# A change to a kernel

A Trainium2 kernel in raw Bass. Each change is traced through the code before it is run; then its result is given, and at the end why.

## The inputs

The reference program's inputs, by name, type and shape:

~~~text
L0_attn_x: float32 [16, 256, 128]
L0_attn_w_qkv: float32 [128, 384]
L0_attn_w_out: float32 [128, 128]
L0_attn_b_out: float32 [128]
L0_attn_proj: float32 [16, 8, 32]
L0_ffn_router_w: float32 [8, 128]
L0_ffn_router_b: float32 [8]
L0_ffn_temperature: float32 [1]
L0_ffn_wg: float32 [8, 128, 256]
L0_ffn_wp: float32 [8, 128, 256]
L0_ffn_wo: float32 [8, 256, 128]
~~~

## The kernel

This version passes the check below. Parts that the changes do not touch are left out, as marked.

~~~python
from contextlib import ExitStack
import concourse.bass as bass
from concourse import mybir
F32 = mybir.dt.float32
F32R = mybir.dt.float32r
I32 = mybir.dt.int32
ALU = mybir.AluOpType
ACT = mybir.ActivationFunctionType
AX_X = mybir.AxisListType.X
P = 128
LN_EPS = 1e-5
DEN_EPS = 1e-6
GATE_EPS = 1e-8
SINKHORN_ITERS = 3
SQRT_TABLE = "sqrt_and_others"
EXP_LN_TABLE = "natural_log_exp_and_others"
def build_program(nc, x, wqT, wkT, wv, w_out, b_out, proj, router_wT, router_b, temperature, w_expert, out):
    D = wv.shape[0]
    NT = x.shape[1] // D
    NB = NT // 2
    HEADS, F = 16, proj.shape[1]
    HD = D // HEADS
    E = router_wT.shape[1]
    FF = w_expert.shape[2] // 3
    FC = FF // P
    FEAT = HEADS * F
    CH = FEAT // P
    HC = HEADS // CH
    VC = HC * HD
    AUG = VC + HC
    TOPK = 2
    ST = 256
    SLOT_TILES = (NT * P * TOPK - E) // ST + E
    LOOP = 6
    GROUP = 4
    NG = NT // GROUP
    BY_ACT = 2
    LOOP_FROM = 2
    LINKS = 8
    EARLY = 14
    FLIGHT = 4
    PER_TWO = 10
    LEAD = 1
    YR = 16
    DX = D + 16
    USED = D + 2
    SPARE = SLOT_TILES * ST
    TOKENS = NT * P
    slots_x = nc.dram_tensor("slots_x", [SLOT_TILES * ST, DX], F32, kind="Internal").ap()
    rows_y = nc.dram_tensor("rows_y", [SLOT_TILES * ST + TOPK * TOKENS, D], F32, kind="Internal").ap()
    with ExitStack() as ctx:
        def sb(name, shape, dt=F32):
            return ctx.enter_context(nc.sbuf_tensor(name, shape, dt))
        def sem(name):
            return ctx.enter_context(nc.semaphore(name))
        ident = sb("ident", [P, P])
        ones = sb("ones", [P, P])
        earlier = sb("earlier", [P, P])
        earlier_r, ones_r = sb("earlier_r", [P, P], F32R), sb("ones_r", [P, P], F32R)
        head_of_row = sb("head_of_row", [P, HEADS])
# ... lines 61 to 66 left out
        gap = sb("gap", [P, 2 * SLOT_TILES])
        acc = sb("acc", [P, NT, D])
        xn = sb("xn", [P, NT, DX])
        v_aug = sb("v_aug", [P, NT, CH * AUG])
        wqT_sb, wkT_sb, wv_sb, w_out_sb = (sb(n, [P, D]) for n in ("wqT_sb", "wkT_sb", "wv_sb", "w_out_sb"))
# ... lines 72 to 95 left out
        W = NT * E
# ... lines 97 to 102 left out
        gate_sum, gate_inv, best_rank = (sb(n, [P, NT]) for n in ("gate_sum", "gate_inv", "best_rank"))
        top = [sb(f"top{k}", [P, NT]) for k in range(TOPK)]
        chosen = [sb(f"chosen{k}", [P, W]) for k in range(TOPK)]
        is_best, ranked = (sb(n, [P, W]) for n in ("is_best", "ranked"))
        mask = sb("mask", [P, W], F32R)
        top_sum, top_inv = sb("top_sum", [P, NT]), sb("top_inv", [P, NT])
        second_weight = sb("second_weight", [P, NT])
        prefix, start = (sb(n, [P, E, NT]) for n in ("prefix", "start"))
        position, picked = sb("position", [P, W]), [sb(f"picked{k}", [P, W]) for k in range(TOPK)]
# ... lines 112 to 128 left out
        bank = [ctx.enter_context(nc.psum_tensor(f"bank{i}", [P, 512], F32)) for i in range(8)]
        V_BANK, Z_BANK, QT_BANK, KV_BANK, ROUTE_BANK = 0, 1, 5, 6, 7
        ND = CH * AUG
# ... lines 132 to 140 left out
        xnT_ready, xnT_copied, scores_ready, base_added = (
            sem(n) for n in ("xnT_ready", "xnT_copied", "scores_ready", "base_added"))
# ... lines 143 to 150 left out
        attT_ready, attT_copied, proj_ready, acc_added = (
            sem(n) for n in ("attT_ready", "attT_copied", "proj_ready", "acc_added"))
# ... lines 153 to 161 left out
        scattered = [sem(f"scattered{i}") for i in range(FLIGHT)]
# ... lines 163 to 165 left out
        meta_set, weights_set, bias_added = sem("meta_set"), sem("weights_set"), sem("bias_added")
# ... lines 167 to 171 left out
        added_by_pool, added_by_dve = sem("added_by_pool"), sem("added_by_dve")
        out_stored = sem("out_stored")
        N_FEATURE_WEIGHTS, N_WEIGHTS = 3, 5
        def routing_tile(j):
            return (j % 2) * NB + j // 2
        def by_tile(t):
            return t[:, :].rearrange("p (i e) -> p i e", e=E)
        def by_expert(t):
            return t[:, :].rearrange("p (e i) -> p i e", e=E)
        def wide(t, n):
            return t[:, :].unsqueeze(2).broadcast_to([P, t.shape[1], n])
        def over_tiles(t, n):
            return t[:, :].unsqueeze(1).broadcast_to([P, n, t.shape[1]])
        def xnT(j):
            return v_aug[:, j, 0:P]
        def xnT_group(g):
            return v_aug[:, g * GROUP:(g + 1) * GROUP, 0:P]
        def v_group(g):
            return v_aug[:, g * GROUP:(g + 1) * GROUP, :].rearrange("p j (c a) -> p (j c) a", a=AUG)
        def by_token_tile(t):
            return t.rearrange("p (j d) -> p j d", d=P)
        def v_bank(g):
            return bank[(KV_BANK, V_BANK)[g % 2]]
        def qT_bank(h, route):
            return QT_BANK if h == 0 or route else ROUTE_BANK
        def late(v, n):
            return not isinstance(v, int) or v >= n
        def attend_early(engine, step, ahead_of_last=None):
            step(-1, -1, 1, back=False, tail=False, route=True)
            step(0, 0, 0, tail=False, route=True)
            for b in range(1, EARLY):
                if b == EARLY - 1 and ahead_of_last:
                    ahead_of_last()
                step(b, b // 2, b % 2)
        def attend_late(step):
            for b in range(EARLY, NB + 1):
                step(b, b // 2, b % 2, front=b + 1 < NB, back=b < NB)
        def ahead(n, q, r):
            return LOOP * q + r + n, q + (r + n) // LOOP, (r + n) % LOOP
        def y_tile(r, t):
            return xn[:, 2 * (r % YR) + t, 0:D]
        def y_plane(k, g):
            whole = (xn, w_tile)[k][:, :, :].rearrange("p j d -> p (j d)")
            return whole[:, g * GROUP * D:(g + 1) * GROUP * D]
        def in_token_order(t, col):
            return t[:, :, col].rearrange("p (n two) -> p two n", two=2)
        def in_routing_order(t):
            return t[:, :].rearrange("p (two n) -> p two n", two=2)
        def store_group(engine, g, added, before):
            engine.wait_ge(added, TOPK * (before + 1))
            cols = slice(g * GROUP * D, (g + 1) * GROUP * D)
            engine.dma_start(out[:, cols], acc[:, g * GROUP:(g + 1) * GROUP, :].rearrange("p j d -> p (j d)"))\
                .then_inc(out_stored, 16)
        def combine(engine, k, g, added, before):
            engine.wait_ge(plane_landed[k][g], 16)
            if k == 1:
                engine.wait_ge(added, TOPK * before + 1)
            tiles = acc[:, g * GROUP:(g + 1) * GROUP, :].rearrange("p j d -> p (j d)")
            engine.tensor_tensor(tiles, y_plane(k, g), tiles, ALU.add).then_inc(added, 1)
        def exists(k):
            return not isinstance(k, int) or k < SLOT_TILES
        def experts(engine, step):
            for k in range(LOOP):
                step(k // LOOP, k % LOOP)
            last = (SLOT_TILES - LOOP + 1) // LOOP
            with engine.Fori(1, last) as q:
                for r in range(LOOP):
                    step(q, r)
            for k in range(LOOP * last, SLOT_TILES):
                step(k // LOOP, k % LOOP)
        block = ctx.enter_context(nc.Block())
        @block.sync
        def _(sp):
            for g in range(NG):
                cols = slice(g * GROUP * D, (g + 1) * GROUP * D)
                sp.dma_start(acc[:, g * GROUP:(g + 1) * GROUP, :].rearrange("p j d -> p (j d)"),
                             x[:, cols]).then_inc(x_landed[g], 16)
            for dst, src in ((wv_sb[:, :], wv), (w_out_sb[:, :], w_out), (b_out_sb[:, :], b_out.broadcast_to([P, D])),
                             (router_b_sb[:, :], router_b.broadcast_to([P, E])),
                             (temp_sb[:, :], temperature.broadcast_to([P, 1]))):
                sp.dma_start(dst, src).then_inc(weights_landed, 16)
            sp.wait_ge(zeros_set, 1)
            ZR = ST * SLOT_TILES // P
            for r in range(0, ZR, 2):
                rows = slots_x.rearrange("(p r) d -> p (r d)", p=P)
                sp.dma_start(rows[:, r * DX:(r + 2) * DX], zeros).then_inc(zeros_landed, 16)
            expert_reg = sp.alloc_register("expert_reg")
            xs = slots_x.rearrange("(k t p) d -> k p t d", t=2, p=P)
            def load_rows(k, q, r):
                if late(k, LOOP):
                    sp.wait_ge(y_copied, k - LOOP + 1)
                sp.dma_start(x_tile[r][:, :, :],
                             xs[bass.ds(k, 1), :, :, 0:USED].rearrange("a p t d -> (a p) t d"))\
                    .then_inc(rows_landed[r], 16)
            def load_weights(k, q, r):
                sp.reg_load(expert_reg, expert_i[0:1, bass.ds(k, 1)])
                e = bass.ds(sp.snap(expert_reg, min_val=0, max_val=E - 1), 1)
                if late(k, LOOP):
                    sp.wait_ge(y_ready, k - LOOP + 1)
                sp.dma_start(w_tile[:, r, :], w_expert[e, :, :].rearrange("a p n -> (a p) n"))\
                    .then_inc(w_landed[r], 16)
            def expert_step(q, r):
                weights, rows = ahead(LOOP - 1, q, r), ahead(4, q, r)
                if exists(weights[0]) and late(weights[0], LOOP):
                    load_weights(*weights)
                if exists(rows[0]):
                    load_rows(*rows)
            sp.wait_ge(zeros_landed, 16 * (ST * SLOT_TILES // P // 2))
            sp.wait_ge(experts_ready, 1)
            for k in range(LOOP):
                load_weights(*ahead(k, 0, 0))
            for i in range(FLIGHT):
                sp.wait_ge(scattered[i], 16 * NT * TOPK // FLIGHT)
            for k in range(4):
                load_rows(*ahead(k, 0, 0))
            experts(sp, expert_step)
            for n in range(YR):
                r = (SLOT_TILES + n) % YR
                sp.wait_ge(y_sent[r], 2 * 16 * len(range(r, SLOT_TILES, YR)))
            planes = rows_y[SPARE:SPARE + TOPK * TOKENS, :].rearrange("(k p j) d -> k p (j d)", k=TOPK, p=P)
            for n in range(NG // 2):
                for g in (n, NG // 2 + n):
                    for k in range(TOPK):
                        sp.dma_start(y_plane(k, g), planes[k, :, g * GROUP * D:(g + 1) * GROUP * D])\
                            .then_inc(plane_landed[k][g], 16)
            for g in range(NG // 2):
                store_group(sp, g, added_by_pool, g)
            sp.wait_ge(out_stored, 16 * NG)
        @block.gpsimd
        def _(pool):
            def row_after(k):
                pool.iota(xn[:, :, D], pattern=[[1, NT]], base=SPARE + k * TOKENS, channel_multiplier=NT,
                          allow_small_or_imprecise_dtypes=True).then_inc(meta_set, 1)
            pool.memset(head_of_row[:, :], 1.0).then_inc(head_set, 1)
            pool.memset(eps_tile[:, :], LN_EPS).then_inc(consts_set, 1)
            pool.memset(ones[:, :], 1.0).then_inc(consts_set, 1)
            pool.wait_ge(head_set, 1)
            pool.affine_select(out=head_of_row[:, :], in_=head_of_row[:, :], compare_op=ALU.is_ge, fill=0.0, base=0,
                               pattern=[[-HD, HEADS]], channel_multiplier=1).then_inc(head_set, 1)
            pool.memset(zeros, 0.0).then_inc(zeros_set, 1)
            pool.wait_ge(head_set, 2)
            pool.affine_select(out=head_of_row[:, :], in_=head_of_row[:, :], compare_op=ALU.is_ge, fill=0.0,
                               base=HD - 1, pattern=[[HD, HEADS]], channel_multiplier=-1).then_inc(head_set, 1)
            pool.memset(ident[:, :], 0.0).then_inc(zeros_set, 1)
            pool.memset(xn[:, :, D:DX], 0.0).then_inc(zeros_set, 1)
            pool.memset(earlier[:, :], 1.0).then_inc(zeros_set, 1)
            pool.memset(scan_keep[:, :, :], 1.0).then_inc(zeros_set, 1)
            pool.wait_ge(zeros_set, 5)
            pool.affine_select(out=ident[:, :], in_=ident[:, :], compare_op=ALU.not_equal, fill=1.0, base=0,
                               pattern=[[-1, P]], channel_multiplier=1).then_inc(ident_set, 1)
            pool.affine_select(out=earlier[:, :], in_=earlier[:, :], compare_op=ALU.is_ge, fill=0.0, base=-1,
                               pattern=[[1, P]], channel_multiplier=-1).then_inc(consts_set, 1)
            pool.wait_ge(consts_set, 3)
            pool.tensor_copy(earlier_r[:, :], earlier[:, :]).then_inc(consts_set, 1)
            pool.tensor_copy(ones_r[:, :], ones[:, :]).then_inc(consts_set, 1)
            row_after(0)
            pool.iota(spare_row[:, :], pattern=[[P, 2 * SLOT_TILES]], base=0, channel_multiplier=1,
                      allow_small_or_imprecise_dtypes=True).then_inc(consts_set, 1)
            pool.memset(scan_keep[:, :, 0:1], 0.0).then_inc(consts_set, 1)
            pool.iota(rank_of_expert[:, :], pattern=[[-1, E]], base=E, channel_multiplier=0,
                      allow_small_or_imprecise_dtypes=True).then_inc(consts_set, 1)
            pool.iota(tile_number[:, :, :], pattern=[[ST, SLOT_TILES], [0, E]], base=0, channel_multiplier=0,
                      allow_small_or_imprecise_dtypes=True).then_inc(consts_set, 1)
            for g in range(NG):
                pool.wait_ge(rstd_done, g + 1)
                for t in range(GROUP - BY_ACT):
                    j = g * GROUP + t
                    ins = pool.tensor_scalar(xn[:, j, 0:D], acc[:, j, :], moments[:, j, 0:1], rstd[:, j:j + 1],
                                             ALU.subtract, ALU.mult)
                ins.then_inc(xn_by_pool, 1)
            for g in range(NG):
                cols = slice(g * GROUP * P, (g + 1) * GROUP * P)
                pool.wait_ge(xnT_copied, g + 1)
                pool.tensor_copy(by_token_tile(xnT_high[:, cols]), xnT_group(g)).then_inc(xnT_rounded, 1)
# ... lines 346 to 348 left out
                    .then_inc(xnT_split, 1)
            def set_ones(g):
                pool.wait_ge(v_ready, g + 1)
                pool.wait_ge(xnT_split, g + 1)
                pool.memset(v_group(g)[:, :, VC:AUG], 1.0).then_inc(ones_set, 1)
            def half_tile(n):
                return n // 2, slice(n % 2 * D // 2, (n % 2 + 1) * D // 2)
            def add_xn(n):
                j, cols = half_tile(n)
                pool.tensor_tensor(acc[:, j, cols], acc[:, j, cols], xn[:, j, cols], ALU.add).then_inc(base_added, 1)
            def add_bias(g):
                tiles = acc[:, g * GROUP:(g + 1) * GROUP, :]
                pool.tensor_tensor(tiles, tiles, over_tiles(b_out_sb, GROUP), ALU.add).then_inc(bias_added, 1)
            pool.wait_ge(weights_landed, 16 * N_WEIGHTS)
            pool.wait_ge(xn_by_pool, NG)
            pool.wait_ge(xn_by_act, NG)
            for g in range(NG - 2):
                set_ones(g)
                add_bias(g)
            pool.wait_ge(gates_exped, 1)
            parts = by_tile(gate_exp)
            for n in range(3):
                half, to = E >> (n + 1), (gate_half, gate_quarter, gate_sum)[n]
                if n >= 1:
                    pool.wait_ge(gates_summed, n)
                to = to[:, :].rearrange("p (i e) -> p i e", e=half)
                pool.tensor_tensor(to, parts[:, :, 0:half], parts[:, :, half:2 * half], ALU.add).then_inc(gates_summed, 1)
                parts = to
            pool.wait_ge(gates_summed, 3)
            pool.tensor_scalar(gate_sum[:, :], gate_sum[:, :], GATE_EPS, None, ALU.add).then_inc(gates_summed, 1)
            for g in range(NG - 2, NG):
                set_ones(g)
            pool.wait_ge(zeros_landed, 16 * (ST * SLOT_TILES // P // 2))
            pool.wait_ge(weights_set, TOPK)
            for k in range(TOPK):
                pool.wait_ge(slots_ready, k + 1)
                pool.wait_ge(bias_added, NG - 2)
                if k == 1:
                    pool.wait_ge(base_added, NT)
                    for i in range(FLIGHT):
                        pool.wait_ge(scattered[i], 16 * NT // FLIGHT)
                    for g in range(NG - 2, NG):
                        add_bias(g)
                    row_after(1)
                    pool.tensor_copy(in_token_order(xn, D + 1), in_routing_order(second_weight)).then_inc(meta_set, 1)
                    pool.wait_ge(meta_set, 3)
                for j in range(NT):
                    i = routing_tile(j)
                    n = k * NT + j
                    if n >= FLIGHT:
                        pool.wait_ge(scattered[n % FLIGHT], 16 * (n // FLIGHT))
                    pool.wait_ge(z_shifted, 4 * LOOP_FROM - LEAD + 8 * n // PER_TWO)
                    pool.indirect_dma_start(slots_x, bass.IndirectOffsetOnAxis(slot_i[k][:, i:i + 1], 0),
                                            xn[:, j, :], None).then_inc(scattered[n % FLIGHT], 16)
                    add_xn(n)
            def send_rows(k):
                pool.wait_ge(y_copied, k + 1)
                for t in range(2):
                    pool.indirect_dma_start(rows_y, bass.IndirectOffsetOnAxis(row_i[:, k, t:t + 1], 0), y_tile(k, t), None)\
                        .then_inc(y_sent[k % YR], 16)
                    pool.memset(gap[:, 2 * k + t:2 * k + t + 1], 0.0)
            pool.wait_ge(acc_added, EARLY - 1)
            for k in range(SLOT_TILES):
                send_rows(k)
            pool.wait_ge(acc_added, GROUP // 2 * (NG // 2))
            for n in range(NG // 2):
                for k in range(TOPK):
                    combine(pool, k, n, added_by_pool, n)
        CONSTS = 9
        @block.tensor
        def _(pe):
            def feature_weights():
                pe.wait_ge(diag_ready, 1)
                diag = proj_diag[:, :, :].rearrange("p h f -> p (h f)")
                pe.matmul(bank[2][:, :], wkT_sb[:, :], diag, start=True, stop=True).then_inc(w_feat_ready, 1)
                pe.matmul(bank[3][:, :], wqT_sb[:, :], diag, start=True, stop=True).then_inc(w_feat_ready, 1)
            def keep_warm(n, free_bank):
                for _ in range(n):
                    pe.matmul(bank[free_bank][:, 0:P], ones[:, :], ones[:, :], start=True, stop=True)
            def transposes(g):
                if g >= 2:
                    pe.wait_ge(xnT_copied, g - 1)
                pe.wait_ge(xn_by_pool, g + 1)
                pe.wait_ge(xn_by_act, g + 1)
                for t in range(GROUP):
                    mm = pe.transpose(bank[g % 2][:, t * P:(t + 1) * P], xn[:, g * GROUP + t, 0:D], ident[:, :])
                mm.then_inc(xnT_ready, 1)
            def router(g):
                pe.wait_ge(xnT_copied, g + 1)
                for t in range(GROUP):
                    j = g * GROUP + t
                    i = routing_tile(j)
                    mm = pe.matmul(bank[ROUTE_BANK][:, i * E:(i + 1) * E], xnT(j),
                                   router_sb[:, :], start=True, stop=True)
                mm.then_inc(scores_ready, 1)
            pe.wait_ge(consts_set, 2)
# ... lines 445 to 453 left out
            def xT(t, f, half):
                return t[:, (2 * f + half) * P:(2 * f + half + 1) * P]
            def z(n, f):
                if n == 0:
                    pe.wait_ge(xnT_split, f // 2 + 1)
                if late(f, 1):
                    pe.wait_ge(z_shifted, 4 * f + n - 3)
                to, half, qk = bank[Z_BANK + n][:, :], n % 2, n // 2
                pe.matmul(to, xT(xnT_high, f, half), w_feat_high[:, qk, :], start=True, stop=False)
                pe.matmul(to, xT(xnT_high, f, half), w_feat_low[:, qk, :], start=False, stop=False)
                pe.matmul(to, xT(xnT_low, f, half), w_feat_high[:, qk, :], start=False, stop=True).then_inc(z_ready, 1)
            def values(g):
                if g == 0:
# ... lines 467 to 469 left out
                for t in range(GROUP):
                    mm = pe.matmul(v_bank(g)[:, t * P:(t + 1) * P], xnT(g * GROUP + t), wv_sb[:, :], start=True, stop=True)
                mm.then_inc(v_ready, 1)
            def kv(b, par):
# ... lines 474 to 476 left out
                if late(b, 1):
                    pe.wait_ge(att_ready, b)
                if isinstance(b, int) and b == EARLY:
                    pe.wait_ge(y_copied, SLOT_TILES)
                for c in range(CH):
# ... lines 482 to 485 left out
            def qT(h, b, par, route):
                pe.wait_ge(feat_ready, 4 * b + 3 + h)
                if h == 1 and route:
                    pe.wait_ge(qT_copied, 2 * b + 1)
                elif h == 1:
                    pe.wait_ge(slots_ready, TOPK)
                    pe.wait_ge(qT_copied, 2 * b)
                elif late(b, 2):
                    pe.wait_ge(acc_added, b - 1)
                for c in range(CH):
                    mm = pe.transpose(bank[qT_bank(h, route)][:, c * P:(c + 1) * P],
                                      feat[par][2 + h][:, c * P:(c + 1) * P], ident[:, :])
                mm.then_inc(qT_ready, 1)
            def numden(b, par):
                pe.wait_ge(qT_copied, 2 * b + 2)
                pe.wait_ge(kv_masked, b + 1)
                for h in range(2):
                    for c in range(CH):
                        at = ND + (h * CH + c) * AUG
                        mm = pe.matmul(bank[KV_BANK][:, at:at + AUG], qT_sb[h][:, c * P:(c + 1) * P],
                                       kv_sb[par][:, c, :], start=True, stop=True)
                mm.then_inc(nd_ready, 1)
            def attention_T(b):
                pe.wait_ge(att_ready, b + 1)
                for h in range(2):
                    mm = pe.transpose(bank[V_BANK][:, (2 + h) * P:(3 + h) * P], att[:, h * P:(h + 1) * P],
                                      ident[:, :])
                mm.then_inc(attT_ready, 1)
            def project(b, last, route):
                pe.wait_ge(attT_copied, b + 1)
                if not last:
                    pe.wait_ge(qT_copied, 2 * b + (4 if route else 3))
                for h in range(2):
                    mm = pe.matmul(bank[QT_BANK][:, h * P:(h + 1) * P], attT[:, h * P:(h + 1) * P],
                                   w_out_sb[:, :], start=True, stop=True)
                mm.then_inc(proj_ready, 1)
            def route_link(n):
                part = n % 5
                if n < 0:
                    router(NG - 1)
                elif n >= 5 * SINKHORN_ITERS:
                    if n == 5 * SINKHORN_ITERS + 1:
                        pe.wait_ge(mask_ready, 1)
                        pe.matmul(bank[ROUTE_BANK][:, 0:W], earlier_r[:, :], mask[:, :], start=True, stop=True)
                        pe.matmul(bank[ROUTE_BANK][:, W:2 * W], ones_r[:, :], mask[:, :], start=True, stop=True)\
                            .then_inc(counts_ready, 1)
                elif part == 2:
                    values(2 * (n // 5))
                    pe.wait_ge(row_normed, n // 5 + 1)
                    for h in range(2):
                        mm = pe.transpose(bank[ROUTE_BANK][:, h * P:(h + 1) * P], row_log[:, h * P:(h + 1) * P],
                                          ident[:, :])
                    mm.then_inc(cols_in, 1)
                elif part == 4:
                    values(2 * (n // 5) + 1)
                    pe.wait_ge(col_normed, n // 5 + 1)
                    for h in range(2):
                        mm = pe.transpose(bank[ROUTE_BANK][:, W + h * P:W + (h + 1) * P],
                                          col_log[:, h * P:(h + 1) * P], ident[:, :])
                    mm.then_inc(rows_in, 1)
            def step(b, b_half, par, front=True, back=True, tail=True, route=False):
                f, f_par = b + 1, 1 - par
                link = LINKS * f if route else None
                if route and b < 0:
                    route_link(link - 1)
                if front:
                    z(0, f)
                elif back:
                    keep_warm(6, ROUTE_BANK)
                if route and b >= 0:
                    route_link(link - 1)
                if front:
                    z(1, f)
                if route:
                    for n in range(3):
                        route_link(link + n)
                    z(2, f)
                    route_link(link + 3)
                    route_link(link + 4)
                    z(3, f)
                    route_link(link + 5)
                    route_link(link + 6)
                if back:
                    if route:
                        values(NG - 2)
                        values(NG - 1)
                    kv(b, par)
                if tail:
                    attention_T(b - 1)
                if not front and back:
                    keep_warm(3, ROUTE_BANK)
                if back:
                    qT(0, b, par, route)
                if front and not route:
                    z(2, f)
                if back:
                    qT(1, b, par, route)
                if route and back:
                    route_link(link + LINKS)
                if front and not route:
                    z(3, f)
                if tail:
                    project(b - 1, last=not back, route=route)
                if not front and back:
                    keep_warm(3, Z_BANK)
                if back:
                    numden(b, par)
            pe.wait_ge(xnT_copied, NG)
            pe.wait_ge(w_feat_split, 2)
            attend_early(pe, step)
            def rows_T(k, q, r):
                pe.wait_ge(rows_landed[r], 16 * (q + 1))
                if late(k, 2):
                    pe.wait_ge(xT_low_ready, k - 1)
                for t in range(2):
                    mm = pe.transpose(bank[r % 2][:, t * P:(t + 1) * P], x_tile[r][:, t, 0:D], ident[:, :])
                mm.then_inc(xT_ready, 1)
            def up(k, q, r):
                par = r % 2
# ... lines 605 to 608 left out
                for half in range(2):
                    for c in range(FC):
                        cols = slice(half * FF + c * P, half * FF + (c + 1) * P)
                        to = bank[2 + 2 * half + par][:, c * ST:(c + 1) * ST]
                        pe.matmul(to, w_high[par][:, cols], xT_high[par][:, :], start=True, stop=False)
                        pe.matmul(to, w_high[par][:, cols], xT_low[par][:, :], start=False, stop=False)
                        mm = pe.matmul(to, w_low[par][:, cols], xT_high[par][:, :], start=False, stop=True)
                    mm.then_inc(up_ready, 1)
            def down(k, q, r):
# ... lines 618 to 626 left out
            def expert_step(q, r):
                if exists(ahead(2, q, r)[0]):
                    rows_T(*ahead(2, q, r))
                if exists(ahead(1, q, r)[0]):
                    up(*ahead(1, q, r))
                down(*ahead(0, q, r))
            pe.wait_ge(z_shifted, 4 * (EARLY + 1))
            pe.wait_ge(acc_added, EARLY - 1)
            keep_warm(6, 4)
            rows_T(0, 0, 0)
            rows_T(1, 0, 1)
            keep_warm(4, 4)
            up(0, 0, 0)
            pe.wait_ge(att_ready, EARLY)
            experts(pe, expert_step)
            attend_late(step)
        @block.scalar
        def _(act):
# ... lines 645 to 649 left out
            def root(g):
                act.wait_ge(moments_done, g + 1)
                tiles = slice(g * GROUP, (g + 1) * GROUP)
                act.activation(std[:, tiles], moments[:, tiles, 1], ACT.Sqrt, bias=eps_tile[:, :])\
                    .then_inc(std_done, 1)
            def normalise(g):
                act.wait_ge(shift_done, g + 1)
                for j in range((g + 1) * GROUP - BY_ACT, (g + 1) * GROUP):
                    ins = act.activation(xn[:, j, 0:D], acc[:, j, :], ACT.Identity, bias=shift[:, j:j + 1],
                                         scale=rstd[:, j:j + 1])
                ins.then_inc(xn_by_act, 1)
            def copy_xnT(g):
                act.wait_ge(xnT_ready, g + 1)
                act.copy(xnT_group(g), by_token_tile(bank[g % 2][:, :])).then_inc(xnT_copied, 1)
# ... lines 664 to 679 left out
            def copy_values(g):
                act.wait_ge(v_ready, g + 1)
                act.wait_ge(xnT_split, g + 1)
                act.copy(v_group(g)[:, :, 0:VC], v_bank(g)[:, :].rearrange("p (b v) -> p b v", v=VC)).then_inc(v_copied, 1)
            def copy_qT(h, b, route):
                act.wait_ge(qT_ready, 2 * b + h + 1)
                if late(b, 1):
                    act.wait_ge(nd_ready, b)
                act.copy(qT_sb[h][:, :], bank[qT_bank(h, route)][:, :]).then_inc(qT_copied, 1)
            def copy_attT(b):
                act.wait_ge(attT_ready, b + 1)
                if late(b, 1):
                    act.wait_ge(proj_ready, b)
                act.copy(attT[:, :], bank[V_BANK][:, 2 * P:4 * P]).then_inc(attT_copied, 1)
            def route_link(n):
                it, part = n // 5, n % 5
                if n == 5 * SINKHORN_ITERS:
                    act.wait_ge(rows_in, SINKHORN_ITERS)
                    act.activation(gate_exp[:, :], bank[ROUTE_BANK][:, W:2 * W], ACT.Exp).then_inc(gates_exped, 1)
                elif n < 5 * SINKHORN_ITERS:
                    if part == 0:
                        act.wait_ge(row_shifted, it + 1)
                        act.activation(row_exp[:, :], row_shift[:, :], ACT.Exp).then_inc(row_exped, 1)
                    elif part == 1:
                        act.wait_ge(row_summed, it + 1)
                        act.activation(row_ln[:, :], row_sum[:, :], ACT.Ln).then_inc(row_lned, 1)
                        copy_values(2 * it)
                    elif part == 3:
                        act.wait_ge(col_maxed, it + 1)
                        act.activation(col_exp[:, :], bank[ROUTE_BANK][:, 0:W], ACT.Exp, bias=col_negmax[:, :],
                                       accum_out=col_sum[:, :]).then_inc(col_summed, 1)
                        act.wait_ge(col_summed, it + 1)
                        act.activation(col_ln[:, :], col_sum[:, :], ACT.Ln).then_inc(col_lned, 1)
                        copy_values(2 * it + 1)
            def step(b, b_half, par, front=True, back=True, tail=True, route=False):
                f, f_par = b + 1, 1 - par
                link = LINKS * f if route else None
                def links(*slots):
                    for n in slots:
                        if route:
                            route_link(link + n)
                links(0)
                if front:
                    features(0, f, f_par)
                links(1, 2)
                if front:
                    features(1, f, f_par)
                links(3, 4)
                if route:
                    features(2, f, f_par)
                    links(5, 6, 7)
                if back and route:
                    copy_values(NG - 2)
                    copy_values(NG - 1)
# ... lines 734 to 737 left out
                if back:
                    copy_qT(1, b, route)
                if front and not route:
                    features(2, f, f_par)
                if front:
                    features(3, f, f_par)
            def rows_high(k, q, r):
                act.wait_ge(xT_ready, k + 1)
                if late(k, 2):
                    act.wait_ge(up_ready, 2 * k - 2)
                act.copy(xT_high[r % 2][:, :], bank[r % 2][:, 0:ST]).then_inc(xT_high_ready, 1)
            def weights_high(k, q, r):
                act.wait_ge(w_landed[r], 16 * (q + 1))
                act.copy(w_high[r % 2][:, :], w_tile[:, r, 0:2 * FF]).then_inc(w_high_ready, 1)
            def first_weights_high():
                for k in range(2):
                    weights_high(k, 0, k)
            def relu(k, q, r):
                act.wait_ge(up_ready, 2 * k + 1)
                if late(k, 2):
                    act.wait_ge(hidden_ready, k - 1)
                act.activation(gate_act[r % 2][:, :], bank[2 + r % 2][:, :], ACT.Relu).then_inc(relu_done, 1)
            def expert_step(q, r):
                if exists(ahead(2, q, r)[0]):
                    rows_high(*ahead(2, q, r))
                    weights_high(*ahead(2, q, r))
                if exists(ahead(1, q, r)[0]):
                    relu(*ahead(1, q, r))
            attend_early(act, step, first_weights_high)
            for k in range(2):
                rows_high(k, 0, k)
            relu(0, 0, 0)
            experts(act, expert_step)
            attend_late(step)
            for n in range(NG // 2):
                store_group(act, NG // 2 + n, added_by_dve, n)
        @block.vector
        def _(dve):
            dve.memset(chunk_mask[:, :], 0.0).then_inc(chunk_mask_set, 1)
            dve.wait_ge(chunk_mask_set, 1)
            for m in range(HC):
                rows = slice(F * m, F * (m + 1))
                dve.memset(chunk_mask[rows, HD * m:HD * (m + 1)], 1.0).then_inc(chunk_mask_set, 1)
                dve.memset(chunk_mask[rows, VC + m:VC + m + 1], 1.0).then_inc(chunk_mask_set, 1)
            def statistics(g):
                dve.wait_ge(x_landed[g], 16)
                for t in range(GROUP):
                    ins = dve.bn_stats(stats[:, g * GROUP + t, :], acc[:, g * GROUP + t, :])
                ins.then_inc(stats_done, 1)
                dve.wait_ge(stats_done, g + 1)
                for t in range(GROUP):
                    ins = dve.bn_aggr(moments[:, g * GROUP + t, :], stats[:, g * GROUP + t, :])
                ins.then_inc(moments_done, 1)
            def scale_and_shift(g):
                tiles = slice(g * GROUP, (g + 1) * GROUP)
                dve.wait_ge(std_done, g + 1)
                dve.reciprocal(rstd[:, tiles], std[:, tiles]).then_inc(rstd_done, 1)
                dve.wait_ge(rstd_done, g + 1)
                dve.scalar_tensor_tensor(shift[:, tiles], moments[:, tiles, 0], -1.0, rstd[:, tiles],
                                         ALU.mult, ALU.mult).then_inc(shift_done, 1)
# ... lines 798 to 814 left out
            def args(n):
                return bank[Z_BANK + n][:, :].rearrange("p (h f) -> p h f", f=F)
            def z_max(n, f):
                dve.wait_ge(z_ready, 4 * f + n + 1)
                dve.tensor_reduce(neg_max[n][:, :], args(n), AX_X, ALU.max, negate=True).then_inc(z_negmax, 1)
            def z_shift(n, f):
                dve.wait_ge(z_negmax, 4 * f + n + 1)
                if late(f, 1):
                    dve.wait_ge(feat_ready, 4 * f + n - 3)
                dve.tensor_tensor(z_sb[n][:, :].rearrange("p (h f) -> p h f", f=F), args(n), wide(neg_max[n], F),
                                  ALU.add).then_inc(z_shifted, 1)
            def mask_kv(b, par):
                dve.wait_ge(kv_ready, b + 1)
                if late(b, 2):
                    dve.wait_ge(nd_ready, b - 1)
                dve.tensor_tensor(kv_sb[par][:, :, :], bank[KV_BANK][:, 0:CH * AUG].rearrange("p (c a) -> p c a", c=CH),
                                  over_tiles(chunk_mask, CH), ALU.mult).then_inc(kv_masked, 1)
            nd = bank[KV_BANK][:, ND:ND + 2 * CH * AUG].rearrange("p (c a) -> p c a", a=AUG)
            def denominators(b):
                dve.wait_ge(nd_ready, b + 1)
                dve.tensor_scalar(den[:, :, :], nd[:, :, VC:AUG], DEN_EPS, None, ALU.add).then_inc(den_step, 1)
            def invert(b):
                dve.wait_ge(den_step, 2 * b + 1)
                dve.reciprocal(inv_den[:, :, :], den[:, :, :]).then_inc(den_step, 1)
            def divide(b):
                dve.wait_ge(den_step, 2 * b + 2)
                if late(b, 1):
                    dve.wait_ge(attT_ready, b)
                dve.tensor_tensor(att[:, :].rearrange("p (c m d) -> p c m d", c=2 * CH, m=HC),
                                  nd[:, :, 0:VC].rearrange("p c (m d) -> p c m d", m=HC),
                                  inv_den[:, :, :].unsqueeze(3).broadcast_to([P, 2 * CH, HC, HD]), ALU.mult)\
                    .then_inc(att_ready, 1)
            def add_projection(b):
                dve.wait_ge(proj_ready, b + 1)
                dve.wait_ge(base_added, 4 * b + 4)
                if b == GROUP // 2 * (NG - 2):
                    dve.wait_ge(bias_added, NG)
                tiles = acc[:, bass.ds(2 * b, 2), :]
                dve.tensor_tensor(tiles, bank[QT_BANK][:, 0:2 * P].rearrange("p (t d) -> p t d", t=2), tiles, ALU.add)\
                    .then_inc(acc_added, 1)
            own = [0]
            def settle(ins):
                own[0] += 1
                ins.then_inc(route_step, 1)
                dve.wait_ge(route_step, own[0])
            def choose(k, values):
                settle(dve.tensor_reduce(top[k][:, :], by_tile(values), AX_X, ALU.max))
                settle(dve.tensor_tensor(by_tile(is_best), by_tile(values), wide(top[k], E), ALU.is_equal))
                settle(dve.tensor_tensor(by_tile(ranked), by_tile(is_best), over_tiles(rank_of_expert, NT), ALU.mult))
                settle(dve.tensor_reduce(best_rank[:, :], by_tile(ranked), AX_X, ALU.max))
                settle(dve.tensor_tensor(by_tile(chosen[k]), by_tile(ranked), wide(best_rank, E), ALU.is_equal))
            def route_link(n):
                it, part = n // 5, n % 5
                if n < 5 * SINKHORN_ITERS:
                    if part == 0:
                        if it == 0:
                            dve.wait_ge(scores_ready, NG)
                            settle(dve.scalar_tensor_tensor(
                                by_tile(scores), bank[ROUTE_BANK][:, 0:W].rearrange("p (i e) -> p i e", e=E),
                                inv_temp[:, :], over_tiles(router_b_sb, NT), ALU.mult, ALU.add))
                            src = scores[:, :]
                        else:
                            dve.wait_ge(rows_in, it)
                            src = bank[ROUTE_BANK][:, W:2 * W]
                        src = src.rearrange("p (i e) -> p i e", e=E)
                        settle(dve.tensor_reduce(row_max[:, :], src, AX_X, ALU.max))
                        dve.tensor_tensor(by_tile(row_shift), src, wide(row_max, E), ALU.subtract)\
                            .then_inc(row_shifted, 1)
                    elif part == 1:
                        dve.wait_ge(row_exped, it + 1)
                        dve.tensor_reduce(row_sum[:, :], by_tile(row_exp), AX_X, ALU.add).then_inc(row_summed, 1)
                    elif part == 2:
                        dve.wait_ge(row_lned, it + 1)
                        dve.tensor_tensor(by_tile(row_log), by_tile(row_shift), wide(row_ln, E), ALU.subtract)\
                            .then_inc(row_normed, 1)
                    elif part == 3:
                        dve.wait_ge(cols_in, it + 1)
                        dve.tensor_reduce(col_negmax[:, :], bank[ROUTE_BANK][:, 0:W], AX_X, ALU.max, negate=True)\
                            .then_inc(col_maxed, 1)
                    elif part == 4:
                        dve.wait_ge(col_lned, it + 1)
                        dve.tensor_scalar(col_log[:, :], bank[ROUTE_BANK][:, 0:W], col_negmax[:, :], col_ln[:, :],
                                          ALU.add, ALU.subtract).then_inc(col_normed, 1)
                elif n == 5 * SINKHORN_ITERS:
                    dve.wait_ge(gates_exped, 1)
                    choose(0, gate_exp)
                elif n == 5 * SINKHORN_ITERS + 1:
                    settle(dve.scalar_tensor_tensor(rest[:, :], chosen[0][:, :], -4.0, gate_exp[:, :], ALU.mult, ALU.add))
                    choose(1, rest)
                    dve.tensor_tensor(by_expert(mask), by_tile(chosen[0]), by_tile(chosen[1]), ALU.add).then_inc(mask_ready, 1)
                elif n == 5 * SINKHORN_ITERS + 2:
                    share()
                    place()
            def share():
                dve.wait_ge(gates_summed, 4)
                settle(dve.reciprocal(gate_inv[:, :], gate_sum[:, :]))
                for k in range(TOPK):
                    settle(dve.tensor_tensor(top[k][:, :], top[k][:, :], gate_inv[:, :], ALU.mult))
                settle(dve.scalar_tensor_tensor(top_sum[:, :], top[0][:, :], GATE_EPS, top[1][:, :], ALU.add, ALU.add))
                settle(dve.reciprocal(top_inv[:, :], top_sum[:, :]))
                dve.wait_ge(meta_set, 1)
                dve.tensor_tensor(in_token_order(xn, D + 1), in_routing_order(top[0]), in_routing_order(top_inv), ALU.mult)\
                    .then_inc(weights_set, 1)
                dve.tensor_tensor(second_weight[:, :], top[1][:, :], top_inv[:, :], ALU.mult).then_inc(weights_set, 1)
            def place():
                dve.wait_ge(counts_ready, 1)
# ... lines 921 to 937 left out
                dve.tensor_scalar(expert_i[:, :], expert_f[:, :], float(E - 1), None, ALU.min).then_inc(experts_ready, 1)
            def step(b, b_half, par, front=True, back=True, tail=True, route=False):
                f = b + 1
                link = LINKS * f if route else None
# ... lines 942 to 984 left out
                if tail:
                    add_projection(b - 1)
                if front and not route:
                    z_shift(3, f)
            dve.wait_ge(chunk_mask_set, 1 + 2 * HC)
# ... lines 990 to 994 left out
            def rows_low(k, q, r):
                dve.wait_ge(xT_high_ready, k + 1)
                dve.tensor_tensor(xT_low[r % 2][:, :], bank[r % 2][:, 0:ST], xT_high[r % 2][:, :].bitcast(F32),
                                  ALU.subtract).then_inc(xT_low_ready, 1)
# ... lines 999 to 1014 left out
            def weights_low(k, q, r):
                dve.wait_ge(w_high_ready, k + 1)
                if late(k, 2):
                    dve.wait_ge(up_ready, 2 * k - 2)
                dve.tensor_tensor(w_low[r % 2][:, :], w_tile[:, r, 0:2 * FF], w_high[r % 2][:, :].bitcast(F32),
                                  ALU.subtract).then_inc(w_low_ready, 1)
            def first_weights_low():
                for k in range(2):
                    weights_low(k, 0, k)
# ... lines 1024 to 1030 left out
            attend_early(dve, step, first_weights_low)
            denominators(EARLY - 1)
            invert(EARLY - 1)
            divide(EARLY - 1)
            for k in range(2):
                rows_low(k, 0, k)
            multiply(0, 0, 0)
            dve.wait_ge(base_added, 2 * NT)
            for k in range(SLOT_TILES):
                expert_step(k // LOOP, k % LOOP)
            def combine_group(n):
                dve.wait_ge(acc_added, GROUP // 2 * (NG // 2 + n + 1))
                for k in range(TOPK):
                    combine(dve, k, NG // 2 + n, added_by_dve, n)
            for b in range(EARLY, NB):
                step(b, b // 2, b % 2, front=b + 1 < NB)
            combine_group(0)
            denominators(NB - 1)
            invert(NB - 1)
            divide(NB - 1)
            combine_group(1)
            combine_group(2)
            add_projection(NB - 1)
            combine_group(3)
def kernel(L0_attn_x, L0_attn_w_qkv, L0_attn_w_out, L0_attn_b_out, L0_attn_proj, L0_ffn_router_w, L0_ffn_router_b,
           L0_ffn_temperature, L0_ffn_wg, L0_ffn_wp, L0_ffn_wo):
    import numpy as np
    import concourse.bacc as bacc
    from concourse.bass_utils import run_bass_kernel_spmd
    x = np.asarray(L0_attn_x)
    B, T, D = x.shape
    NT = B * T // P
    w_qkv = np.asarray(L0_attn_w_qkv)
    wg, wp, wo = (np.asarray(a) for a in (L0_ffn_wg, L0_ffn_wp, L0_ffn_wo))
    E, _, FF = wg.shape
    wo_rows = wo.reshape(E, FF // P, P, D).transpose(0, 2, 1, 3).reshape(E, P, FF // P * D)
    arrays = {
        "x_dram": x.reshape(NT, P, D).transpose(1, 0, 2).reshape(P, NT * D),
        "wqT_dram": w_qkv[:, 0:D].T,
        "wkT_dram": w_qkv[:, D:2 * D].T,
        "wv_dram": w_qkv[:, 2 * D:3 * D],
        "w_out_dram": np.asarray(L0_attn_w_out),
        "b_out_dram": np.asarray(L0_attn_b_out).reshape(1, D),
        "proj_dram": np.asarray(L0_attn_proj).reshape(D, -1),
        "router_wT_dram": np.asarray(L0_ffn_router_w).T,
        "router_b_dram": np.asarray(L0_ffn_router_b).reshape(1, E),
        "temperature_dram": np.asarray(L0_ffn_temperature).reshape(1, 1),
        "w_expert_dram": np.concatenate([wg, wp, wo_rows], axis=2),
    }
    arrays = {n: np.ascontiguousarray(a) for n, a in arrays.items()}
    nc = bacc.Bacc("TRN2", target_bir_lowering=False, num_devices=1)
    args = [nc.dram_tensor(n, a.shape, mybir.dt.from_np(a.dtype), kind="ExternalInput").ap() for n, a in arrays.items()]
    out = nc.dram_tensor("out_dram", (P, NT * D), F32, kind="ExternalOutput").ap()
    build_program(nc, *args, out)
    r = run_bass_kernel_spmd(nc, [arrays], core_ids=[0])
    got = np.asarray(r.results[0]["out_dram"])
    return got.reshape(P, NT, D).transpose(1, 0, 2).reshape(B, T, D)
~~~

## The check

Each version is built for the chip and then run in the instruction-level simulator with its race detector on. The run must end, and the outputs must be finite and agree with the reference within bounds. A version can fail by a data race, a semaphore race, a deadlock, NaN or inf, wrong values, a read of memory that it has not written, or a refusal by the build. The simulator fills memory that was never written with NaN and refuses most reads of bytes that still belong to an earlier tile. The race detector takes semaphore waits and drains, with what follows from them, as order. Queue order serves between TensorE's matmuls and transposes, except in the row-tile case below; on another engine it does not order a compute instruction's write after an earlier compute instruction's read, whatever the distance. It also counts as data races, when nothing orders them, two engines on one PSUM bank and 32-partition quadrant, reads included; two matmuls from different row tiles of one tiling mode into one bank and quadrant; and two Pool instructions in which different Q7 cores both read or both write the same 16 partitions, the cores being counted from each operand's start partition. A wait on an engine's compute instruction covers its earlier compute instructions. Most reads of SBUF or PSUM bytes last written under another tensor's name are refused, padding included.

## Change 1, to the kernel above

~~~diff
--- before.py
+++ after.py
@@ -39,6 +39,7 @@
     LINKS = 8
     EARLY = 14
     FLIGHT = 4
+    SETTLED = 24
     PER_TWO = 10
     LEAD = 1
     YR = 16
@@ -296,12 +297,20 @@
                             .then_inc(plane_landed[k][g], 16)
             for g in range(NG // 2):
                 store_group(sp, g, added_by_pool, g)
-            sp.wait_ge(out_stored, 16 * NG)
+            sp.wait_ge(out_stored, 16 * (NG + 1))
         @block.gpsimd
         def _(pool):
-            def row_after(k):
-                pool.iota(xn[:, :, D], pattern=[[1, NT]], base=SPARE + k * TOKENS, channel_multiplier=NT,
-                          allow_small_or_imprecise_dtypes=True).then_inc(meta_set, 1)
+            def row_after(k, first, end):
+                pool.iota(xn[:, first:end, D], pattern=[[1, end - first]], base=SPARE + k * TOKENS + first,
+                          channel_multiplier=NT, allow_small_or_imprecise_dtypes=True).then_inc(meta_set, 1)
+            def second_choice(first, end, part):
+                for i in range(FLIGHT):
+                    pool.wait_ge(scattered[i], 16 * (end // FLIGHT))
+                row_after(1, first, end)
+                halves = slice(first // 2, end // 2)
+                pool.tensor_copy(in_token_order(xn, D + 1)[:, :, halves], in_routing_order(second_weight)[:, :, halves])\
+                    .then_inc(meta_set, 1)
+                pool.wait_ge(meta_set, 3 + 2 * part)
             pool.memset(head_of_row[:, :], 1.0).then_inc(head_set, 1)
             pool.memset(eps_tile[:, :], LN_EPS).then_inc(consts_set, 1)
             pool.memset(ones[:, :], 1.0).then_inc(consts_set, 1)
@@ -324,7 +333,7 @@
             pool.wait_ge(consts_set, 3)
             pool.tensor_copy(earlier_r[:, :], earlier[:, :]).then_inc(consts_set, 1)
             pool.tensor_copy(ones_r[:, :], ones[:, :]).then_inc(consts_set, 1)
-            row_after(0)
+            row_after(0, 0, NT)
             pool.iota(spare_row[:, :], pattern=[[P, 2 * SLOT_TILES]], base=0, channel_multiplier=1,
                       allow_small_or_imprecise_dtypes=True).then_inc(consts_set, 1)
             pool.memset(scan_keep[:, :, 0:1], 0.0).then_inc(consts_set, 1)
@@ -364,7 +373,6 @@
             pool.wait_ge(xn_by_act, NG)
             for g in range(NG - 2):
                 set_ones(g)
-                add_bias(g)
             pool.wait_ge(gates_exped, 1)
             parts = by_tile(gate_exp)
             for n in range(3):
@@ -382,19 +390,13 @@
             pool.wait_ge(weights_set, TOPK)
             for k in range(TOPK):
                 pool.wait_ge(slots_ready, k + 1)
-                pool.wait_ge(bias_added, NG - 2)
-                if k == 1:
-                    pool.wait_ge(base_added, NT)
-                    for i in range(FLIGHT):
-                        pool.wait_ge(scattered[i], 16 * NT // FLIGHT)
-                    for g in range(NG - 2, NG):
-                        add_bias(g)
-                    row_after(1)
-                    pool.tensor_copy(in_token_order(xn, D + 1), in_routing_order(second_weight)).then_inc(meta_set, 1)
-                    pool.wait_ge(meta_set, 3)
                 for j in range(NT):
                     i = routing_tile(j)
                     n = k * NT + j
+                    if k == 1 and j == 0:
+                        second_choice(0, SETTLED, 0)
+                    if k == 1 and j == SETTLED:
+                        second_choice(SETTLED, NT, 1)
                     if n >= FLIGHT:
                         pool.wait_ge(scattered[n % FLIGHT], 16 * (n // FLIGHT))
                     pool.wait_ge(z_shifted, 4 * LOOP_FROM - LEAD + 8 * n // PER_TWO)
@@ -407,6 +409,10 @@
                     pool.indirect_dma_start(rows_y, bass.IndirectOffsetOnAxis(row_i[:, k, t:t + 1], 0), y_tile(k, t), None)\
                         .then_inc(y_sent[k % YR], 16)
                     pool.memset(gap[:, 2 * k + t:2 * k + t + 1], 0.0)
+            pool.wait_ge(base_added, 2 * NT)
+            for g in range(NG):
+                pool.wait_ge(acc_added, min(GROUP // 2 * (g + 1), EARLY - 1))
+                add_bias(g)
             pool.wait_ge(acc_added, EARLY - 1)
             for k in range(SLOT_TILES):
                 send_rows(k)
@@ -556,6 +562,9 @@
                     route_link(link - 1)
                 if front:
                     z(1, f)
+                if front and not route:
+                    z(2, f)
+                    z(3, f)
                 if route:
                     for n in range(3):
                         route_link(link + n)
@@ -576,14 +585,10 @@
                     keep_warm(3, ROUTE_BANK)
                 if back:
                     qT(0, b, par, route)
-                if front and not route:
-                    z(2, f)
                 if back:
                     qT(1, b, par, route)
                 if route and back:
                     route_link(link + LINKS)
-                if front and not route:
-                    z(3, f)
                 if tail:
                     project(b - 1, last=not back, route=route)
                 if not front and back:
@@ -769,8 +774,13 @@
             relu(0, 0, 0)
             experts(act, expert_step)
             attend_late(step)
-            for n in range(NG // 2):
+            for n in range(NG // 2 - 1):
                 store_group(act, NG // 2 + n, added_by_dve, n)
+            act.wait_ge(added_by_dve, TOPK * (NG // 2))
+            for b in range(NB - 2, NB):
+                act.wait_ge(acc_added, b + 1)
+                act.dma_start(out[:, 2 * b * D:2 * (b + 1) * D], acc[:, 2 * b:2 * b + 2, :].rearrange("p j d -> p (j d)"))\
+                    .then_inc(out_stored, 16)
         @block.vector
         def _(dve):
             dve.memset(chunk_mask[:, :], 0.0).then_inc(chunk_mask_set, 1)
@@ -847,7 +857,7 @@
             def add_projection(b):
                 dve.wait_ge(proj_ready, b + 1)
                 dve.wait_ge(base_added, 4 * b + 4)
-                if b == GROUP // 2 * (NG - 2):
+                if b == EARLY - 1:
                     dve.wait_ge(bias_added, NG)
                 tiles = acc[:, bass.ds(2 * b, 2), :]
                 dve.tensor_tensor(tiles, bank[QT_BANK][:, 0:2 * P].rearrange("p (t d) -> p t d", t=2), tiles, ALU.add)\
@@ -1050,8 +1060,11 @@
             divide(NB - 1)
             combine_group(1)
             combine_group(2)
+            dve.wait_ge(acc_added, NB - 1)
+            for k in range(TOPK):
+                combine(dve, k, NG - 1, added_by_dve, NG // 2 - 1)
+            dve.wait_ge(added_by_dve, TOPK * (NG // 2))
             add_projection(NB - 1)
-            combine_group(3)
 def kernel(L0_attn_x, L0_attn_w_qkv, L0_attn_w_out, L0_attn_b_out, L0_attn_proj, L0_ffn_router_w, L0_ffn_router_b,
            L0_ffn_temperature, L0_ffn_wg, L0_ffn_wp, L0_ffn_wo):
     import numpy as np
~~~

### Trace

1. The hunks, in order.
 - `SETTLED = 24` is new.
 - SP's last wait becomes `16 * (NG + 1)` on `out_stored`.
 - `row_after` takes a range, and `second_choice` is new. They touch xn columns D and D+1, `meta_set` and `scattered`.
 - Pool's `add_bias(g)` leaves the `set_ones` loop.
 - The k loop loses `wait_ge(bias_added, NG - 2)`, `wait_ge(base_added, NT)`, the two late `add_bias` calls and the old second-choice block. It gains two `second_choice` calls.
 - All `add_bias` calls now stand before `send_rows`, behind `base_added` and `acc_added`.
 - PE issues `z(2, f)` and `z(3, f)` (banks 3 and 4) before `kv`.
 - ACT stores group 7 in two halves.
 - DVE waits for `bias_added` at b = EARLY - 1.
 - DVE combines group 7 before `add_projection(NB - 1)`.

2. Sizes. `combine_group(0..3)` gives NG = 8, so NT = 32 and NB = 16. Two 128-column halves of W give E = 8, and SLOT_TILES = 8184 // 256 + 8 = 39.

3. `out_stored`: SP stores groups 0 to 3 (4), and ACT stores groups 4 to 6 (3) plus two halves (2). That is 9 DMAs, 144 = 16 * 9, and the wait asks for the full total. For b = 14 and 15 the columns 2bD to 2(b+1)D are tiles 28 to 31, so nothing is missed.

4. `second_choice(0, 24, 0)` runs at n = 32. Could a scatter still read tiles 0 to 23? Each `scattered[i]` has one DMA in flight, because n waits for `16 * (n // FLIGHT)`. A value of 96 therefore means n = 0 to 23 of that residue have landed. Scatters n = 28 to 31 may be in flight, but they read tiles 28 to 31. The iota writes column D of tiles 0 to 23 only, and the copy with halves 0:12 writes tiles 2n + two, also 0 to 23. These are disjoint.

5. `second_choice(24, 32, 1)` runs at n = 56 and waits for 128, which is all of k = 0. Scatters n = 52 to 55 read tiles 20 to 23. The row value is SPARE + TOKENS + 24 plus the offset, as before, and the weight slice 12:16 matches `routing_tile`. `meta_set` goes 1, 3, 5, and the waits are for 3 and 5. DVE waits for 1 before it raises `weights_set`, and Pool raises `meta_set` again only after that, so no wait is ambiguous.

6. Early z on PE. `z(3, b+1)` waits for `z_shifted` 4(b+1), the shift of (3, b). DVE does that in its step b-1, after `add_projection(b-2)`, which needs PE's `project(b-2)` in PE step b-1. All of that precedes PE step b, so no cycle forms. The z order is still 0, 1, 2, 3, so the `z_ready` counts hold.

7. In step 14, `z(2, 15)` and `z(3, 15)` now precede the `y_copied` wait in `kv`. Do banks 3 and 4 still serve the experts? `up` uses banks 2 to 5; tile 38 has r = 2 and so uses banks 2 and 4. `down` is partly left out, but it must consume what `multiply(38)` makes from those banks. The old `z(1, 15)` into bank 2 precedes the same wait. On the printed lines this closes. The z waits of 59 and 60 were met before the experts.

8. Bias against projections. For g = 6 (tiles 24 to 27) Pool waits for min(14, 13) = 13, so projection 12 is done. Projection 13 waits for `bias_added` 8. For g = 7, projections 14 and 15 come later on DVE. For g = 0 the wait is 2, covering projections 0 and 1. Can it hang? `acc_added` reaches 13 in DVE step 13, before the experts, and needs `base_added` 52, raised in the scatter loop. `wait_ge(base_added, 2 * NT)` orders `add_xn` before the bias. No deadlock.

9. DVE tail. After `add_projection(14)` `acc_added` is 15. `combine` for group 7 waits for `added` 7 when k = 1. Then `wait_ge(added_by_dve, 8)` precedes `add_projection(15)` on tiles 30 and 31. ACT's first half waits for `added_by_dve` 8 and `acc_added` 15, its second for 16. All are ordered.

10. Bias against Pool's own `combine`. The removed line `pool.wait_ge(bias_added, NG - 2)` also settled groups 0 to 5 for Pool. Now `add_bias(0..3)` reads and writes acc tiles 0 to 15, and `combine(pool, k, n, ...)` reads and writes the same tiles later on the same queue. Which wait lies between?
 - `wait_ge(acc_added, 8)` is already met at 13, by projections that precede or do not depend on the bias.
 - `y_copied` comes from the expert path, where DVE's only printed Pool wait is `base_added`.
 - DVE's `bias_added` wait comes in `add_projection(13)`, after the experts, and raises `acc_added` to 14, which Pool never awaits.
 - `wait_ge(added, 1)` for k = 1 comes after the first write by k = 0.

11. One path remains: `plane_landed` follows SP's `y_sent` waits, and `y_sent` is raised by indirect DMAs that Pool issues after the bias. Does that cover `add_bias`? The increment belongs to the DMA's completion, not to a Pool compute instruction. The Trainium skill's GPSIMD page says consecutive Pool instructions do not wait for each other across cores; completion gates only a waiter on the instruction's semaphore. The DMA reads `row_i` and `y_tile`, not acc, and was not told to wait for `bias_added`. The `gap` memsets raise nothing. So the write by `combine` after the in-place read by `add_bias` has only queue order, which the check does not accept at any distance. If the detector counts a Pool-issued DMA as covering earlier Pool work, the path closes.

12. Weighing: counts, bank reuse, second-choice ranges and the tail hold. The open point is acc tiles 0 to 3 between Pool's `add_bias` and Pool's first `combine`, with the DMA path as the only possible order. The forecast is a data race there, with real doubt.

Verdict before the run: it fails with a data race (chance of passing: 45 in 100).

### Result

The version failed with a data race.

~~~text
RaceCondition: Single-core race (core 0)
READ(acc) without proper synchronization with prior op WRITE(acc) which is Pool instruction #201, but this READ is only synchronized with Pool instructions through #200.
Prior Instruction I-968 :  PL TensorTensor wait:S[acc_added]>=2 out=[dt.float32@acc_set:[[4096, 128], [1, 512]]] in=[dt.float32@acc_set:[[4096, 128], [1, 512]], dt.float32@b_out_sb_set:[[128, 128], [0, 4], [1, 128]]] op=AluOpType.add  update:S[bias_added]++1
Current Instruction I-1337 :  PL TensorTensor wait:S[plane0_landed0]>=16 out=[dt.float32@acc_set:[[4096, 128], [1, 512]]] in=[dt.float32@xn_set:[[4608, 128], [1, 512]], dt.float32@acc_set:[[4096, 128], [1, 512]]] op=AluOpType.add  update:S[added_by_pool]++1
~~~

## Trying a fix

Step 10 found it: prior I-968, Pool #201, waits for `acc_added` 2, hence `add_bias(0)`; current I-1337, waiting on `plane0_landed0`, is `combine` for k = 0, group 0. Order stops at #200. Pool must wait for `bias_added` before combining any of groups 0 to 3.

~~~diff
--- before.py
+++ after.py
@@ -418,4 +418,5 @@
                 send_rows(k)
             pool.wait_ge(acc_added, GROUP // 2 * (NG // 2))
+            pool.wait_ge(bias_added, NG)
             for n in range(NG // 2):
                 for k in range(TOPK):
~~~

The wait for all 8 `bias_added` increments stands after every `add_bias` and before the first Pool `combine`, so it orders all four groups. It cannot hang: those increments come earlier on Pool and need `acc_added` only to 13, reached before the experts. DVE's groups already follow its own `bias_added` wait. The remaining risk is a later fault hidden by this one, such as in the DVE tail or the two half stores; their counts close, so passing is likely. Chance of passing: 90 in 100.

The patched version passed the check.

The patched version passed, which confirms that the missing order was Pool's own `bias_added`. It was not run on a chip. The patch cures the fault by making every `combine` on Pool follow all eight additions. One wait for `NG` also covers groups 4 to 7, which Pool does not combine, but those additions already stand before `send_rows` on the same queue. No part of the change is given up, and the check asks for no other mending.

## Why change 1 failed

The check takes semaphore waits and drains as order and, between compute instructions, lets queue order serve only on TensorE; the message shows that a DMA that Pool issues later does not cover an earlier Pool compute instruction. Before the change, `pool.wait_ge(bias_added, NG - 2)` in the k loop covered groups 0 to 5, and Pool combines only groups 0 to 3.

Harm on a chip was not tested. Both operands start at partition 0, so the same core writes and reads each byte, while the stale read on the Trainium skill's GPSIMD page concerns a different core. Likely only the checker objects.

The trace in hindsight. Step 10 decided it, by asking which wait still lay between `add_bias` and `combine`.

Step 11 left open whether the path through `y_sent` and `plane_landed` covers `add_bias`; the message settles that it does not. Step 11 named the write by `combine` after the read by `add_bias`; the message reports the read by `combine` after the write by `add_bias`, on the same tiles. Both pairs lack the same wait.

Step 7 rested on the left-out `down` and `multiply`, and step 10 partly on the left-out expert steps. The patched version keeps the early `z` order, and its pass settles step 7 for the simulator.

To carry over. When a compute instruction on an engine other than TensorE is moved past its own engine's completion wait, check that a wait on it, or on a later compute instruction of that engine, directly or through another engine, or an explicit drain of that engine, still precedes the engine's next access to those bytes where either of the two writes them. Under this check, the completion of a DMA that Pool issued afterwards does not stand in for that wait.
